# A change to a kernel

A Trainium2 kernel in raw Bass. Each change is traced through the code before it is run; then its result is given, and at the end why.

## The inputs

From the reference program:

~~~python
kernel_name = 'mk_gnn_resnorm_d1_gnn_r32_1c1727'
_drawn_inputs = setup_inputs
def setup_inputs(seed: int=0):
    np.random.seed(seed)
    _w = jnp.asarray
    def _rec_inputs():
        import jax
        import jax.numpy as jnp
        _gk = jax.random.key(seed)
        x = -0.001812 + 1 * jax.random.normal(jax.random.fold_in(_gk, 1), (3125, 32), jnp.float32)
        _s = jax.random.randint(jax.random.fold_in(_gk, 2), (25000,), 0, 3125, jnp.int32)
        _d = jax.random.randint(jax.random.fold_in(_gk, 3), (25000,), 0, 3125, jnp.int32)
        _loop = jnp.arange(3125, dtype=jnp.int32)
        src = jnp.concatenate([_s, _d, _loop])
        dst = jnp.concatenate([_d, _s, _loop])
        _o = jnp.argsort(dst, stable=True)
        src = src[_o]
        dst = dst[_o]
        edge_attr_10 = jax.random.uniform(jax.random.fold_in(_gk, 12), (53125, 10), jnp.float32, 0.0, 0.999998)
        edge_attr_3 = 0.00158508 + 0.999651 * jax.random.normal(jax.random.fold_in(_gk, 13), (53125, 3), jnp.float32)
        edge_weight = jax.random.uniform(jax.random.fold_in(_gk, 14), (53125,), jnp.float32, 0.0, 0.999997)
        return (x, src, dst, edge_attr_10, edge_attr_3, edge_weight)
    x, src, dst, edge_attr_10, edge_attr_3, edge_weight = _rec_inputs()
    def _L0_gnn_setup():
        import jax, jax.numpy as jnp
        import numpy as np
        SQRT3 = 3.0 ** 0.5
        def _mlp(emb, w1, w2):
            h = jax.nn.relu(emb @ w1 / jnp.sqrt(jnp.float32(w1.shape[0])))
            return h @ w2 / jnp.sqrt(jnp.float32(w2.shape[0]))
        key = jax.random.key(seed)
        ks = jax.random.split(key, 10)
        N, E = (10000, 5000)
        x = jax.random.normal(ks[0], (N, 32), jnp.float32)
        edge_src = jax.random.randint(ks[1], (E,), 0, N)
        edge_dst = jax.random.randint(ks[2], (E,), 0, N)
        edge_vec = jax.random.normal(ks[3], (E, 3), jnp.float32)
        emb = jax.random.uniform(ks[4], (E, 10), jnp.float32)
        norm = jax.random.uniform(ks[5], (E,), jnp.float32)
        fc1_w1 = jax.random.normal(ks[6], (10, 16), jnp.float32)
        fc1_w2 = jax.random.normal(ks[7], (16, 512), jnp.float32)
        fc2_w1 = jax.random.normal(ks[8], (10, 16), jnp.float32)
        fc2_w2 = jax.random.normal(ks[9], (16, 384), jnp.float32)
        return dict(x=x, edge_src=edge_src, edge_dst=edge_dst, edge_vec=edge_vec, emb=emb, norm=norm, num_nodes=N, fc1_w1=fc1_w1, fc1_w2=fc1_w2, fc2_w1=fc2_w1, fc2_w2=fc2_w2)
    _L0_gnn_all = _L0_gnn_setup()
    _L0_gnn_in = {k: v for k, v in _L0_gnn_all.items() if k in ('fc1_w1', 'fc1_w2', 'fc2_w1', 'fc2_w2')}
    del _L0_gnn_all
    return {'x': x, 'src': src, 'dst': dst, 'edge_attr_10': edge_attr_10, 'edge_attr_3': edge_attr_3, 'edge_weight': edge_weight, 'L0_gnn_fc1_w1': _L0_gnn_in['fc1_w1'], 'L0_gnn_fc1_w2': _L0_gnn_in['fc1_w2'], 'L0_gnn_fc2_w1': _L0_gnn_in['fc2_w1'], 'L0_gnn_fc2_w2': _L0_gnn_in['fc2_w2']}
def setup_inputs(seed=0):
    import zlib
    import numpy as np
    out = dict(_drawn_inputs(seed))
    spreads = {}
    factors = {}
    for name, (base, spread) in spreads.items():
        noise = np.random.default_rng([zlib.crc32(name.encode()), seed]).standard_normal(out[name].shape)
        drawn = base * np.exp(spread * noise) if base else spread * noise
        out[name] = jnp.asarray(drawn.astype(out[name].dtype))
    for name, factor in factors.items():
        out[name] = (out[name] * factor).astype(out[name].dtype)
    return out
~~~

## The kernel

This version passes the check below. Parts that the changes do not touch are left out, as marked.

~~~python
import math
from contextlib import ExitStack
import concourse.bass as bass
from concourse import mybir
F32 = mybir.dt.float32
BF16 = mybir.dt.bfloat16
I32 = mybir.dt.int32
ALU = mybir.AluOpType
ACT = mybir.ActivationFunctionType
AX = mybir.AxisListType
N = 3125
E = 53125
D = 32
P = 125
T = 5
BE = P * T
NB = E // BE
J = 16
W = 8
V1 = 16
V2 = 8
K1 = 6
K2 = 8
C1 = 4 * V1 * W
C2 = 6 * V2 * W
WIN = 64
HALF1 = 2
KS1 = K1 - 1
KS2 = K2 - 2
SLOTS = ((0, 0), (0, 1), (0, 2), (1, 0), (1, 1), (2, 0))
S = len(SLOTS)
NT = N // P
RING = 4
GROUPS = (((0, 2, 0), (2, 2, 2), (4, 1, 0)), ((0, 2, 2), (2, 2, 0), (4, 1, 2)))
NG = len(GROUPS[0])
SQRT3 = math.sqrt(3.0)
EPS = 1e-5
class Block:
    def __init__(self, turn, c):
        self.turn, self.c = turn, c
    def __add__(self, d):
        return Block(self.turn, self.c + d)
    def times(self, k, plus=0):
        if isinstance(self.turn, int):
            return k * (RING * self.turn + self.c) + plus
        return self.turn * (RING * k) + (k * self.c + plus)
    def turns(self, k, plus=0):
        return self.turn * k + (k * (self.c // RING) + plus)
    def pairs(self, k, plus=0):
        return self.turn * (RING // 2 * k) + (k * (self.c // 2) + plus)
    @property
    def known(self):
        return self.c if isinstance(self.turn, int) else min(max(self.c, RING), NB - RING)
    @property
    def real(self):
        return 0 <= self.c < NB or not isinstance(self.turn, int)
def program(nc, x, src, dst, emb, vec, weight, w11, w12, w21, w22, out):
    ctx = ExitStack()
    with ctx:
        def sb(name, shape, dt=F32):
            return ctx.enter_context(nc.sbuf_tensor(name, shape, dt))
        def sem(name):
            return ctx.enter_context(nc.semaphore(name))
        ident = sb("ident", [128, 128])
        iota_i = sb("iota_i", [P, P], I32)
        iota = sb("iota", [P, P])
        ones = sb("ones", [P, 1])
        slot_mask = sb("slot_mask", [S * J, 4])
        w2f = sb("w2f", [S * J, C1 + C2])
        w2part = [sb(f"w2part{n}", [S * J, C1 + C2], BF16) for n in range(3)]
        w2s = sb("w2s", [S * J, C1 + C2], BF16)
        w1bd = sb("w1bd", [T * 10, T, 2, J])
        ident_h = sb("ident_h", [P, P], BF16)
        rank_i = sb("rank_i", [WIN, 1], I32)
        rank = sb("rank", [WIN, 1])
        no_rows = sb("no_rows", [WIN, D])
        dst_b = sb("dst_b", [NB, BE], I32)
        dstf_b = sb("dstf_b", [NB, BE])
        wgt_b = sb("wgt_b", [NB, BE])
        n2_b = sb("n2_b", [NB, BE])
        nrm_b = sb("nrm_b", [NB, BE])
        inv_b = sb("inv_b", [NB, BE])
        place_b = sb("place_b", [NB, BE])
        ext = sb("ext", [NB, 4])
        misfits = sb("misfits", [1, 1], I32)
        bases = sb("bases", [1, NB], I32)
        geo_dram = nc.dram_tensor("geo_dram", (E, 5), F32, kind="Internal").ap()
        place_dram = nc.dram_tensor("place_dram", (E,), F32, kind="Internal").ap()
        x_dram = nc.dram_tensor("x_dram", (N + WIN, D), F32, kind="Internal").ap()
        src_r = [sb(f"src{n}", [P, T], I32) for n in range(RING)]
        dst_r = [sb(f"dst{n}", [P, T], I32) for n in range(RING)]
        emb_r = [sb(f"emb{n}", [P, T * 10]) for n in range(RING)]
        geo_r = [sb(f"geo{n}", [P, T, 5]) for n in range(RING)]
        x_r = [sb(f"x{n}", [P, T, 2, D]) for n in range(RING)]
        h_r = [sb(f"h{n}", [P, T, 2, J]) for n in range(2)]
        hp_r = [sb(f"hp{n}", [P, 2, T, S, J], BF16) for n in range(2)]
        ht_r = [[sb(f"ht{k}_{n}", [S * J, T * P], BF16) for n in range(2)] for k in range(2)]
        f1_r = [sb(f"f1_{n}", [P, T, K1, V1]) for n in range(2)]
        f2_r = [sb(f"f2_{n}", [P, T, K2, V2]) for n in range(2)]
        embt_r = [sb(f"embt{n}", [T * 10, P]) for n in range(2)]
        p1_r = [sb(f"p1_{n}", [P, T, K1, V1, W]) for n in range(2)]
        p2_r = [sb(f"p2_{n}", [P, T, K2, V2, W]) for n in range(2)]
        vec_b = p2_r[1][0:NB].rearrange("p t k u w -> p (t k u w)")[:, 0:3 * BE].rearrange("p (e k) -> p e k", k=3)
        geo_b = p1_r[1][0:NB].rearrange("p t k u w -> p (t k u w)")[:, 0:5 * BE].rearrange("p (e k) -> p e k", k=5)
        th_r = [sb(f"th{n}", [P, T, 2, W]) for n in range(2)]
        eo_r = [sb(f"eo{n}", [P, T, W + D]) for n in range(2)]
        oh_r = [sb(f"oh{n}", [P, T, WIN]) for n in range(2)]
        far = sb("far", [P, T, WIN])
        place_r = [sb(f"place{n}", [WIN, BE]) for n in range(2)]
        window_r = [sb(f"window{n}", [WIN, D]) for n in range(2)]
        far_t = sb("far_t", [WIN, T, P])
        oht_r = [sb(f"oht{n}", [WIN, T, P]) for n in range(2)]
        tmp1 = sb("tmp1", [P, T, 3, V1])
        tmp5 = sb("tmp5", [P, T, V1])
        tmp2 = sb("tmp2", [P, T, 3, W])
        tmp3 = sb("tmp3", [P, T, 3, W])
        tmp4 = sb("tmp4", [P, T, 3, W])
        acc = sb("acc", [D, N + WIN])
        eo_all = sb("eo_all", [P, NB, T * D])
        eo_s = sb("eo_s", [P, T, D])
        dst_all = sb("dst_all", [P, NB, T], I32)
        dst_w = sb("dst_w", [P, T])
        oh_w = sb("oh_w", [P, T, P])
        xn = sb("xn", [P, NT, D])
        yn = sb("yn", [P, NT, D])
        st = sb("st", [P, 6, NT])
        ps = ctx.enter_context(nc.psum_tensor("ps", [128, 8, 512], F32))
        embt_ps = ps[0:T * 10, 6, 0:P]
        h_ps = ps[0:P, 6, 128:128 + T * 2 * J]
        rows_ps = ps[0:P, 6, 288:288 + T * D].rearrange("p (t d) -> p t d", t=T)
        ht_ps = ps[0:S * J, 7, :].bitcast(BF16)[:, 0:T * (P + 1)].rearrange("r (t e) -> r t e", t=T)[:, :, 0:P]
        node_ps = ps[0:D, 7, 384:384 + WIN]
        sum1 = ps[0:P, 4, 0:T * KS1 * W].rearrange("p (t g w) -> p t g w", t=T, g=KS1)
        sum2 = ps[0:P, 5, 0:T * KS2 * W].rearrange("p (t g w) -> p t g w", t=T, g=KS2)
        w1_loaded = sem("w1_loaded")
        w2_loaded = sem("w2_loaded")
        bases_loaded = sem("bases_loaded")
        nodes_loaded = sem("nodes_loaded")
        vec_loaded = sem("vec_loaded")
        dst_loaded = sem("dst_loaded")
        weight_loaded = sem("weight_loaded")
        pool_consts = sem("pool_consts")
        zeroed = sem("zeroed")
        iota_ready = sem("iota_ready")
        ident_ready = sem("ident_ready")
        geo_copied = sem("geo_copied")
        w2_scaled = sem("w2_scaled")
        w2_part = sem("w2_part")
        w2_rest = sem("w2_rest")
        w2_ready = sem("w2_ready")
        setup_step = sem("setup_step")
        norm_ready = sem("norm_ready")
        geo_ready = sem("geo_ready")
        geo_stored = sem("geo_stored")
        misfit_parts = sem("misfit_parts")
        misfit_sum = sem("misfit_sum")
        misfits_ready = sem("misfits_ready")
        idx_loaded = [sem(f"idx_loaded{n}") for n in range(RING)]
        emb_loaded = [sem(f"emb_loaded{n}") for n in range(RING)]
        geo_loaded = [sem(f"geo_loaded{n}") for n in range(RING)]
        window_loaded = [sem(f"window_loaded{n}") for n in range(2)]
        place_ready = sem("place_ready")
        place_stored = sem("place_stored")
        x_stored = sem("x_stored")
        far_t_done = sem("far_t_done")
        oht_done = sem("oht_done")
        rows_done = sem("rows_done")
        rows_copied = sem("rows_copied")
        rows_final = [sem(f"rows_final{n}") for n in range(RING)]
        gathered = [sem(f"gathered{n}") for n in range(RING)]
        gather_turn = sem("gather_turn")
        embt_done = sem("embt_done")
# ... lines 173 to 214 left out
        HEAD = 5
        TURNS = (NB - 2 - HEAD) // RING
        def steps(eng, step, lead):
            for c in range(HEAD):
                step(Block(0, c))
            with eng.Fori(0, TURNS) as turn:
                for c in range(HEAD, HEAD + RING):
                    step(Block(turn, c))
            for c in range(HEAD + RING * TURNS, NB + lead):
                step(Block(0, c))
        def directions(b, v):
            return geo_r[b.c % RING][:, :, 0:3].unsqueeze(3).to_broadcast([P, T, 3, v])
        @block.sync
        def _(sp):
            def load(b):
                n = b.c % RING
                if b.known >= RING:
                    sp.wait_ge(gathered[n], b.turns(T * 16))
                    sp.wait_ge(rows_final[n], b.turns(T * 16))
                at = b.times(BE)
                sp.dma_start(src_r[n][:], src[bass.ds(at, BE)].rearrange("(p t) -> p t", t=T)).then_inc(idx_loaded[n], 16)
                sp.dma_start(dst_r[n][:], dst[bass.ds(at, BE)].rearrange("(p t) -> p t", t=T)).then_inc(idx_loaded[n], 16)
                if b.known >= RING:
                    sp.wait_ge(embt_done, b.times(1, 1 - RING))
                sp.dma_start(emb_r[n][:], emb[bass.ds(at, BE), :].rearrange("(p t) k -> p (t k)", t=T)).then_inc(emb_loaded[n], 16)
            def load_geo(b):
                n = b.c % RING
                if b.known >= RING:
                    sp.wait_ge(eo_done, b.times(1, 1 - RING))
                    sp.wait_ge(far_done, b.times(1, 1 - RING))
                sp.dma_start(geo_r[n][:], geo_dram[bass.ds(b.times(BE), BE), :].rearrange("(p t) k -> p t k", t=T)).then_inc(geo_loaded[n], 16)
            def load_window(b):
                n = b.c % 2
                if b.known >= 2:
                    sp.wait_ge(far_t_done, b.times(1, -1))
                    sp.wait_ge(rows_done, b.times(1, -1))
                sp.dma_start(place_r[n][:], place_dram[bass.ds(b.times(BE), BE)].unsqueeze(0)
                             .to_broadcast([WIN, BE])).then_inc(window_loaded[n], 16)
                base = sp.value_load(bases[0:1, bass.ds(b.times(1), 1)], min_val=0, max_val=N - 1)
                sp.dma_start(window_r[n][:], x_dram[bass.ds(base, WIN), :]).then_inc(window_loaded[n], 16)
            def keep(b):
                sp.wait_ge(eo_done, b.times(1, 1))
                sp.dma_start(eo_all[:, bass.ds(b.times(1), 1), :].rearrange("p b (t d) -> p (b t) d", t=T),
                             eo_r[b.c % 2][:, :, W:W + D]).then_inc(eo_kept[b.c % 2], 16)
# ... lines 259 to 264 left out
            sp.dma_start(bases[:], dst.rearrange("(b e) -> e b", b=NB)[0:1, :],
                         allow_slow_non_contiguous=True).then_inc(bases_loaded, 16)
            sp.dma_start(wgt_b[:], weight.rearrange("(b e) -> b e", b=NB)).then_inc(weight_loaded, 16)
            for t in range(T):
# ... lines 269 to 290 left out
            def step(b):
                if (b + 6).real:
                    load(b + 6)
                    load_window(b + 6)
                if (b + RING).real:
                    load_geo(b + RING)
                if b.real:
                    keep(b)
# ... lines 299 to 318 left out
        def _(pool):
            nc.gpsimd.memset(w1bd[:].rearrange("r t n j -> r (t n j)"), 0.0).then_inc(zeroed, 1)
            nc.gpsimd.memset(no_rows[:], 0.0).then_inc(zeroed, 1)
            nc.gpsimd.memset(ones[:], 1.0).then_inc(pool_consts, 1)
            nc.gpsimd.iota(iota_i[:], pattern=[[1, P]], base=0, channel_multiplier=0).then_inc(pool_consts, 1)
            nc.gpsimd.iota(rank_i[:], pattern=[[0, 1]], base=0, channel_multiplier=1).then_inc(pool_consts, 1)
# ... lines 325 to 328 left out
            def gathers(b, first, end):
                n = b.c % RING
                if first == 0:
                    pool.wait_ge(idx_loaded[n], b.turns(32, 32))
                    if b.known >= RING:
                        pool.wait_ge(f1_copied, b.times(5, 5 - 5 * RING))
                    pool.sem_inc(gather_turn, 1)
                for t in range(first, end):
                    nc.gpsimd.indirect_dma_start(
                        x_r[n][:, t, 0, :], None, x, bass.IndirectOffsetOnAxis(src_r[n][:, t:t + 1], axis=0)
                    ).then_inc(gathered[n], 16)
            def rows_at_destinations(b, general):
                n = b.c % RING
                if general:
                    pool.wait_ge(rows_copied, b.times(1, 1))
                    pool.sem_inc(gather_turn, 1)
                    for t in range(T):
                        nc.gpsimd.indirect_dma_start(
                            x_r[n][:, t, 1, :], None, x, bass.IndirectOffsetOnAxis(dst_r[n][:, t:t + 1], axis=0)
                        ).then_inc(rows_final[n], 16)
                else:
                    pool.sem_inc(rows_final[n], T * 16)
            def f1_make(b):
                n, f1 = b.c % RING, f1_r[b.c % 2]
                pool.wait_ge(geo_loaded[n], b.turns(16, 16))
                pool.wait_ge(f1_copied, b.times(5, 5))
                nc.gpsimd.tensor_tensor(tmp1[:], f1[:, :, 3:6, :], directions(b, V1), ALU.mult).then_inc(f1_step, 1)
                pool.wait_ge(f1_step, b.times(2, 1))
                nc.gpsimd.tensor_tensor(tmp5[:], tmp1[:, :, 0, :], tmp1[:, :, 1, :], ALU.add).then_inc(f1_step, 1)
                pool.wait_ge(f1_step, b.times(2, 2))
                nc.gpsimd.tensor_tensor(f1[:, :, 0, :], tmp5[:], tmp1[:, :, 2, :], ALU.add).then_inc(f1_made, 1)
            def h_rest(b, part):
                pool.wait_ge(part_ready[part], b.times(1, 1))
                slot = [n for n, (k, _) in enumerate(SLOTS) if k == part][0]
                h = h_r[b.c % 2][:]
                nc.gpsimd.tensor_tensor(h, h, hp_r[b.c % 2][:, :, :, slot, :].rearrange("p k t j -> p t k j"),
                                        ALU.subtract).then_inc(rest_ready, 1)
            def run(general):
                def step(b):
                    if (b + 3).real:
                        gathers(b + 3, 0, 1)
                    if (b + 1).real:
                        h_rest(b + 1, 1)
                        f1_make(b + 1)
                    if (b + 3).real:
                        gathers(b + 3, 1, 3)
                    if (b + 2).real:
                        h_rest(b + 2, 0)
                    if (b + 3).real:
                        gathers(b + 3, 3, T)
                    if (b + 2).real:
                        rows_at_destinations(b + 2, general)
# ... lines 381 to 386 left out
            with pool.If(flag):
                run(True)
            with pool.Else():
                run(False)
        @block.scalar
        def _(act):
            def slots(w):
                return w.unsqueeze(0).to_broadcast([S, J, w.shape[1]])
# ... lines 395 to 404 left out
            def f1_copies(b):
                n, f1 = b.c % RING, f1_r[b.c % 2]
                act.wait_ge(gathered[n], b.turns(T * 16, T * 16))
                act.wait_ge(rows_final[n], b.turns(T * 16, T * 16))
                if b.known >= 2:
                    act.wait_ge(p1_done, b.times(2 * NG, -2 * NG))
                xs = x_r[n][:]
                for k, of in ((1, xs[:, :, :, 0:8]), (2, xs[:, :, :, 0:8])) + tuple(
                        (3 + k, xs[:, :, :, 8 + k:D:3]) for k in range(3)):
                    nc.scalar.copy(f1[:, :, k, :].rearrange("p t (h u) -> p t h u", h=2), of).then_inc(f1_copied, 1)
            def one_hot(b):
                n = b.c % RING
                act.wait_ge(geo_loaded[n], b.turns(16, 16))
                if b.known >= 1:
                    act.wait_ge(oh_done, b.times(1))
                for t in range(T):
                    last = nc.scalar.activation(far[:, t, :], iota[:, 0:WIN], ACT.Abs, bias=geo_r[n][:, t, 3:4])
                last.then_inc(far_done, 1)
                act.wait_ge(far_done, b.times(1, 1))
                if b.known >= 2:
                    act.wait_ge(node_done, b.times(1, -1))
                nc.scalar.activation(oh_r[b.c % 2][:], far[:], ACT.Relu, scale=-1.0, bias=ones[:]).then_inc(oh_done, 1)
            def f2_copies(b):
                if b.known >= 2:
                    act.wait_ge(p2_done, b.times(2 * NG, -2 * NG))
                act.wait_ge(sum1_done, b.times(1, 1))
                nc.scalar.copy(f2_r[b.c % 2][:, :, 2:5, :],
                               sum1[:, :, 0:1, :].to_broadcast([P, T, 3, W])).then_inc(f2_copied, 1)
            def tanhs(b):
                if b.known >= 2:
                    act.wait_ge(eo_done, b.times(1, -1))
                act.wait_ge(sum2_done, b.times(1, 1))
                nc.scalar.activation(th_r[b.c % 2][:], sum2[:, :, 0:2, :], ACT.Tanh).then_inc(tanh_done, 1)
            def hidden(b):
                act.wait_ge(h_done, b.times(1, 1))
                if b.known >= 2:
                    act.wait_ge(part_ready[2], b.times(1, -1))
                nc.scalar.activation(h_r[b.c % 2][:].rearrange("p t n j -> p (t n j)"), h_ps, ACT.Relu,
                                     scale=1.0 / math.sqrt(10.0)).then_inc(h_ready, 1)
            def h_part(b, part):
                slots = [n for n, (k, _) in enumerate(SLOTS) if k == part]
                if part == 0:
                    act.wait_ge(h_ready, b.times(1, 1))
                    if b.known >= 2:
                        act.wait_ge(ht_done[1], b.times(1, -1))
                else:
                    act.wait_ge(rest_ready, b.times(2, part))
                hp, h = hp_r[b.c % 2], h_r[b.c % 2]
                for k in range(2):
                    last = nc.scalar.copy(hp[:, k, :, slots[0]:slots[-1] + 1, :],
                                          h[:, :, k, :].unsqueeze(2).to_broadcast([P, T, len(slots), J]))
                last.then_inc(part_ready[part], 1)
            def ht_copy(b, k):
                if b.known >= 2:
                    act.wait_ge((w1_done, w2_done)[k], b.times(NG, -NG))
                act.wait_ge(ht_done[k], b.times(1, 1))
                nc.scalar.copy(ht_r[k][b.c % 2][:].rearrange("r (t e) -> r t e", t=T), ht_ps).then_inc(ht_copied[k], 1)
            def embt_copy(b):
                if b.known >= 2:
                    act.wait_ge(h_done, b.times(1, -1))
                act.wait_ge(rows_done, b.times(1, 1))
                nc.scalar.copy(embt_r[b.c % 2][:], embt_ps).then_inc(embt_copied, 1)
            def destination_hot(b):
                n = b.c % 2
                act.wait_ge(window_loaded[n], b.pairs(32, 32))
                if b.known >= 1:
                    act.wait_ge(oht_done, b.times(1))
                nc.scalar.activation(far_t[:], place_r[n][:].rearrange("m (p t) -> m t p", t=T), ACT.Abs,
                                     bias=rank[:]).then_inc(far_t_done, 1)
                act.wait_ge(far_t_done, b.times(1, 1))
                if b.known >= 2:
                    act.wait_ge(rows_done, b.times(1, -1))
                nc.scalar.activation(oht_r[n][:], far_t[:], ACT.Relu, scale=-1.0, bias=ones[0:WIN, :]).then_inc(oht_done, 1)
            def rows_copy(b):
                act.wait_ge(rows_done, b.times(1, 1))
                nc.scalar.copy(x_r[b.c % RING][:, :, 1, :], rows_ps).then_inc(rows_copied, 1)
            def step(b):
                if (b + -1).real:
                    f2_copies(b + -1)
                if (b + 2).real:
                    embt_copy(b + 2)
                    rows_copy(b + 2)
                if (b + 1).real:
                    f1_copies(b + 1)
                    h_part(b + 1, 2)
                if (b + 2).real:
                    hidden(b + 2)
                    h_part(b + 2, 0)
                if (b + 1).real:
                    ht_copy(b + 1, 0)
                if (b + -2).real:
                    tanhs(b + -2)
                    one_hot(b + -2)
                if (b + 3).real:
                    destination_hot(b + 3)
                if (b + 1).real:
                    ht_copy(b + 1, 1)
                if (b + 2).real:
                    h_part(b + 2, 1)
# ... lines 504 to 519 left out
            act.wait_ge(var_ready, 1)
            nc.scalar.activation(st[:, 2, :], st[:, 1, :], ACT.Sqrt).then_inc(std_ready, 1)
        @block.vector
        def _(dve):
            setup = [0]
            def link(ins):
                setup[0] += 1
                ins.then_inc(setup_step, 1)
                dve.wait_ge(setup_step, setup[0])
            dve.wait_ge(pool_consts, 5)
            nc.vector.tensor_copy(ident_h[:], ident[0:P, 0:P]).then_inc(ident_ready, 1)
            nc.vector.tensor_copy(iota[:], iota_i[:]).then_inc(iota_ready, 1)
            rows = ident[0:S * J, 0:S * J].rearrange("p (s j) -> p s j", s=S)
            for n, (a, b, c) in enumerate(((0, 4, 3), (1, 5, 3), (2, 3, 1), (5, 6, 1))):
                link(nc.vector.tensor_reduce(slot_mask[:, n:n + 1], rows[:, a:b:c, :], AX.XY, ALU.add))
            link(nc.vector.tensor_tensor(slot_mask[:, 0:1], slot_mask[:, 0:1], slot_mask[:, 3:4], ALU.add))
            nc.vector.tensor_copy(rank[:], rank_i[:]).then_inc(iota_ready, 1)
            dve.wait_ge(dst_loaded, 16)
            link(nc.vector.tensor_copy(dstf_b[:], dst_b[:]))
            nc.vector.tensor_scalar(place_b[:], dstf_b[:], -1.0, dstf_b[:, 0:1], ALU.mult, ALU.add).then_inc(place_ready, 1)
            dve.wait_ge(vec_loaded, 16)
            link(nc.vector.tensor_tensor(geo_b[:, :, 0:3], vec_b, vec_b, ALU.mult))
            link(nc.vector.tensor_reduce(n2_b[:], geo_b[:, :, 0:3], AX.X, ALU.add))
            dve.wait_ge(place_ready, 1)
            link(nc.vector.tensor_reduce(ext[:, 0:1], place_b[:], AX.X, ALU.max))
            link(nc.vector.tensor_reduce(ext[:, 1:2], place_b[:], AX.X, ALU.min))
            link(nc.vector.tensor_scalar(ext[:, 0:1], ext[:, 0:1], 0.0, None, ALU.is_gt))
            link(nc.vector.tensor_scalar(ext[:, 1:2], ext[:, 1:2], 1.0 - WIN, None, ALU.is_lt))
            nc.vector.tensor_tensor(ext[:, 2:3], ext[:, 0:1], ext[:, 1:2], ALU.add).then_inc(misfit_parts, 1)
            dve.wait_ge(misfit_sum, 1)
            nc.vector.tensor_copy(misfits[:], ps[0:1, 5, 0:1]).then_inc(misfits_ready, 1)
            dve.wait_ge(norm_ready, 1)
            link(nc.vector.reciprocal(inv_b[:], nrm_b[:]))
            link(nc.vector.tensor_tensor(dstf_b[:], n2_b[:], inv_b[:], ALU.mult))
            link(nc.vector.tensor_tensor(dstf_b[:], dstf_b[:], inv_b[:], ALU.mult))
            link(nc.vector.tensor_scalar(dstf_b[:], dstf_b[:], -0.5, 1.5, ALU.mult, ALU.add))
            link(nc.vector.tensor_tensor(inv_b[:], inv_b[:], dstf_b[:], ALU.mult))
            dve.wait_ge(geo_copied, 2)
            nc.vector.tensor_tensor(geo_b[:, :, 0:3], vec_b, inv_b[:].unsqueeze(2).to_broadcast([NB, BE, 3]),
                                    ALU.mult).then_inc(geo_ready, 1)
            for n in range(2):
                dve.wait_ge(w2_part, n + 1)
                nc.vector.tensor_tensor(w2f[:], w2f[:], w2part[n][:], ALU.subtract).then_inc(w2_rest, 1)
            link(nc.vector.tensor_scalar(w2s[:], w2part[0][:], slot_mask[:, 0:1], None, ALU.mult))
            dve.wait_ge(w2_part, 3)
            for n in (1, 2):
                last = nc.vector.scalar_tensor_tensor(out=w2s[:], in0=w2part[n][:], scalar=slot_mask[:, n:n + 1],
                                                      in1=w2s[:], op0=ALU.mult, op1=ALU.add)
                if n == 1:
                    link(last)
            last.then_inc(w2_ready, 1)
            nc.vector.memset(acc[:], 0.0)
            def f2_make(b, part):
                f2, dirs = f2_r[b.c % 2], directions(b, W)
                if part == 0:
                    dve.wait_ge(f2_copied, b.times(1, 1))
                    nc.vector.tensor_tensor(tmp2[:], sum1[:, :, 1:2, :].to_broadcast([P, T, 3, W]), dirs,
                                            ALU.mult).then_inc(f2_step, 1)
                elif part == 1:
                    dve.wait_ge(f2_step, b.times(5, 1))
                    nc.vector.tensor_tensor(f2[:, :, 5:8, :], tmp2[:], sum1[:, :, 2:5, :], ALU.add).then_inc(f2_step, 1)
                elif part == 2:
                    dve.wait_ge(f2_step, b.times(5, 2))
                    nc.vector.tensor_tensor(tmp3[:], f2[:, :, 5:8, :], dirs, ALU.mult).then_inc(f2_step, 1)
                else:
                    dve.wait_ge(f2_step, b.times(5, 3))
                    for k in range(2):
                        nc.vector.tensor_reduce(f2[:, :, k, :], tmp3[:].rearrange("p t k u -> p t u k"), AX.X,
                                                ALU.add).then_inc(f2_step, 1)
            def times(wps, f, p):
                _, t, k, u, w = p.shape
                k_w = wps.shape[2]
                if k_w == k:
                    return nc.vector.tensor_tensor(p.rearrange("p t k u w -> p t (k u) w"),
                                                   wps.rearrange("p t k (u w) -> p t (k u) w", w=w),
                                                   f.rearrange("p t k u -> p t (k u)").unsqueeze(3).to_broadcast([P, t, k * u, w]),
                                                   ALU.mult)
                return nc.vector.tensor_tensor(p, wps.rearrange("p t k (u w) -> p t k u w", w=w).to_broadcast([P, t, k, u, w]),
                                               f.unsqueeze(4).to_broadcast([P, t, k, u, w]), ALU.mult)
            def products1(b, first, end):
                f1, p1 = f1_r[b.c % 2], p1_r[b.c % 2]
                dve.wait_ge(f1_made, b.times(1, 1))
                if b.known >= 2 and first == 0:
                    dve.wait_ge(sum1_done, b.times(1, -1))
                for n in range(first, end):
                    t, tiles, bank = GROUPS[0][n]
                    wps = ps[0:P, bank:bank + tiles, :].rearrange("p t (g v) -> p t g v", g=4)
                    dve.wait_ge(w1_done, b.times(NG, n + 1))
                    times(wps[:, :, 0:3], f1[:, t:t + tiles, 0:3], p1[:, t:t + tiles, 0:3]).then_inc(p1_done, 1)
                    times(wps[:, :, 3:4], f1[:, t:t + tiles, 3:6], p1[:, t:t + tiles, 3:6]).then_inc(p1_done, 1)
            def fold1(b):
                p1 = p1_r[b.c % 2]
                dve.wait_ge(p1_done, b.times(2 * NG, 2 * NG))
                vv, ss = (p1[:, :, k].rearrange("p t u w -> p t (u w)") for k in (0, 1))
                nc.vector.tensor_tensor(ss, ss, vv, ALU.add).then_inc(fold1_done, 1)
            def halve1(b):
                p1 = p1_r[b.c % 2]
                dve.wait_ge(fold1_done, b.times(1, 1))
                lo, hi = (p1[:, :, 1:K1, a:a + HALF1, :].rearrange("p t k u w -> p t k (u w)") for a in (0, V1 - HALF1))
                nc.vector.tensor_tensor(lo, lo, hi, ALU.add).then_inc(half1_done, 1)
            def products2(b, first, end):
                f2, p2 = f2_r[b.c % 2], p2_r[b.c % 2]
                if first == 0:
                    dve.wait_ge(f2_step, b.times(5, 5))
                    if b.known >= 2:
                        dve.wait_ge(sum2_done, b.times(1, -1))
                for n in range(first, end):
                    t, tiles, bank = GROUPS[1][n]
                    wps = ps[0:P, bank:bank + tiles, 0:C2].rearrange("p t (g v) -> p t g v", g=6)
                    dve.wait_ge(w2_done, b.times(NG, n + 1))
                    times(wps[:, :, 0:5], f2[:, t:t + tiles, 0:5], p2[:, t:t + tiles, 0:5]).then_inc(p2_done, 1)
                    times(wps[:, :, 5:6], f2[:, t:t + tiles, 5:8], p2[:, t:t + tiles, 5:8]).then_inc(p2_done, 1)
            def fold2(b):
                p2 = p2_r[b.c % 2]
                dve.wait_ge(p2_done, b.times(2 * NG, 2 * NG))
                vv, ss = (p2[:, :, k:k + 2].rearrange("p t k u w -> p t (k u w)") for k in (0, 2))
                nc.vector.tensor_tensor(ss, ss, vv, ALU.add).then_inc(fold2_done, 1)
            def output(b, part):
                eo, geo = eo_r[b.c % 2], geo_r[b.c % RING]
                if part == 0:
                    dve.wait_ge(tanh_done, b.times(1, 1))
                    nc.vector.tensor_tensor(tmp4[:], sum2[:, :, 2:3, :].to_broadcast([P, T, 3, W]), directions(b, W),
                                            ALU.mult).then_inc(out_step, 1)
                elif part == 1:
                    dve.wait_ge(out_step, b.times(3, 1))
                    nc.vector.tensor_tensor(tmp4[:], tmp4[:], sum2[:, :, 3:6, :], ALU.add).then_inc(out_step, 1)
                elif part == 2:
                    if b.known >= 2:
                        dve.wait_ge(node_done, b.times(1, -1))
                        dve.wait_ge(eo_kept[b.c % 2], b.pairs(16))
                    nc.vector.tensor_tensor(eo[:, :, 0:2 * W], th_r[b.c % 2][:].rearrange("p t k w -> p t (k w)"),
                                            geo[:, :, 4:5].to_broadcast([P, T, 2 * W]), ALU.mult).then_inc(out_step, 1)
                else:
                    dve.wait_ge(out_step, b.times(3, 3))
                    nc.vector.tensor_tensor(eo[:, :, 2 * W:].rearrange("p t (u k) -> p t k u", k=3), tmp4[:],
                                            eo[:, :, 0:W].unsqueeze(2).to_broadcast([P, T, 3, W]), ALU.mult).then_inc(eo_done, 1)
            def accumulate(b):
                base = dve.value_load(bases[0:1, bass.ds(b.times(1), 1)], min_val=0, max_val=N - 1)
                dve.wait_ge(node_done, b.times(1, 1))
                if b.known >= 1:
                    dve.wait_ge(acc_done, b.times(1))
                nodes = acc[:, bass.ds(base, WIN)]
                nc.vector.tensor_tensor(nodes, nodes, node_ps, ALU.add).then_inc(acc_done, 1)
            def step(b):
                if b.real:
                    products1(b, 0, 2)
                if (b + -3).real:
                    accumulate(b + -3)
                if b.real:
                    products1(b, 2, NG)
                if (b + -1).real:
                    f2_make(b + -1, 0)
                if b.real:
                    fold1(b)
                if (b + -1).real:
                    f2_make(b + -1, 1)
                if b.real:
                    halve1(b)
                if (b + -1).real:
                    f2_make(b + -1, 2)
                if (b + -1).real:
                    f2_make(b + -1, 3)
                if (b + -2).real:
                    output(b + -2, 0)
                if (b + -1).real:
                    products2(b + -1, 0, 1)
                if (b + -2).real:
                    output(b + -2, 1)
                if (b + -1).real:
                    products2(b + -1, 1, NG)
                if (b + -2).real:
                    output(b + -2, 2)
                if (b + -1).real:
                    fold2(b + -1)
                if (b + -2).real:
                    output(b + -2, 3)
            step(Block(0, -2))
            step(Block(0, -1))
            dve.wait_ge(bases_loaded, 16)
            steps(dve, step, 3)
            flag = dve.value_load(misfits[0:1, 0:1], min_val=0, max_val=2 * NB)
            with dve.If(flag):
                dve.wait_ge(fb_loaded, 16)
                dve.wait_ge(acc_done, NB)
                nc.vector.memset(acc[:], 0.0).then_inc(fb_step, 1)
                dve.wait_ge(fb_step, 1)
                with dve.Fori(0, NB) as i:
                    nc.vector.tensor_copy(dst_w[:], dst_all[:, bass.ds(i, 1), :].rearrange("p b t -> p (b t)")).then_inc(fb_step, 1)
                    nc.vector.tensor_copy(eo_s[:].rearrange("p t d -> p (t d)"),
                                          eo_all[:, bass.ds(i, 1), :].rearrange("p b n -> p (b n)")).then_inc(fb_step, 1)
                    dve.wait_ge(fb_step, i * (2 + 2 * NT) + 3)
                    dve.sem_inc(fb_turn, 1)
                    with dve.Fori(0, NT) as m:
                        nc.vector.tensor_tensor(oh_w[:], iota[:].unsqueeze(1).to_broadcast([P, T, P]),
                                                dst_w[:].unsqueeze(2).to_broadcast([P, T, P]), ALU.is_equal).then_inc(fb_oh, 1)
                        dve.wait_ge(fb_oh, i * NT + m + 1)
                        nc.vector.tensor_scalar(dst_w[:], dst_w[:], -float(P), None, ALU.add).then_inc(fb_step, 1)
                        dve.wait_ge(fb_mm, i * NT + m + 1)
                        nodes = acc[:, bass.ds(m * P, P)]
                        nc.vector.tensor_tensor(nodes, nodes, ps[0:D, 0, 0:P], ALU.add).then_inc(fb_step, 1)
                        dve.wait_ge(fb_step, i * (2 + 2 * NT) + m * 2 + 5)
                nc.vector.engine_nop().then_inc(sums_ready, 1)
            with dve.Else():
                dve.wait_ge(acc_done, NB)
                nc.vector.engine_nop().then_inc(sums_ready, 1)
            turned = [0]
            def chain(ins):
                turned[0] += 1
                ins.then_inc(ln_step, 1)
                dve.wait_ge(ln_step, turned[0])
            def wide(a):
                return a.unsqueeze(2).to_broadcast([P, NT, D])
            dve.wait_ge(nodes_loaded, 16)
            dve.wait_ge(nodes_turned, 1)
            chain(nc.vector.tensor_tensor(yn[:].rearrange("p m d -> p (m d)"), xn[:].rearrange("p m d -> p (m d)"),
                                          ps[0:P].rearrange("p b c -> p (b c)")[:, 0:NT * D], ALU.add))
            chain(nc.vector.tensor_reduce(st[:, 0, :], yn[:], AX.X, ALU.add))
            chain(nc.vector.tensor_scalar(st[:, 0, :], st[:, 0, :], 1.0 / D, None, ALU.mult))
            chain(nc.vector.tensor_tensor(yn[:], yn[:], wide(st[:, 0, :]), ALU.subtract))
            chain(nc.vector.tensor_tensor(xn[:], yn[:], yn[:], ALU.mult))
            chain(nc.vector.tensor_reduce(st[:, 5, :], xn[:], AX.X, ALU.add))
            nc.vector.tensor_scalar(st[:, 1, :], st[:, 5, :], 1.0 / D, EPS, ALU.mult, ALU.add).then_inc(var_ready, 1)
            dve.wait_ge(std_ready, 1)
            chain(nc.vector.reciprocal(st[:, 3, :], st[:, 2, :]))
            chain(nc.vector.tensor_tensor(st[:, 4, :], st[:, 3, :], st[:, 1, :], ALU.mult))
            chain(nc.vector.tensor_tensor(st[:, 4, :], st[:, 4, :], st[:, 3, :], ALU.mult))
            chain(nc.vector.tensor_scalar(st[:, 4, :], st[:, 4, :], -0.5, 1.5, ALU.mult, ALU.add))
            chain(nc.vector.tensor_tensor(st[:, 3, :], st[:, 3, :], st[:, 4, :], ALU.mult))
            nc.vector.tensor_tensor(yn[:], yn[:], wide(st[:, 3, :]), ALU.mult).then_inc(y_ready, 1)
        @block.tensor
        def _(pe):
            idn = ident[0:P, 0:P]
            pe.wait_ge(pool_consts, 5)
            def ht(b, k):
                pe.wait_ge(part_ready[2], b.times(1, 1))
                if k == 1:
                    pe.wait_ge(ht_copied[0], b.times(1, 1))
                elif b.known >= 1:
                    pe.wait_ge(ht_copied[1], b.times(1))
                if k == 0 and b.known >= 4:
                    pe.wait_ge(acc_done, b.times(1, -3))
                for t in range(T):
                    last = nc.tensor.transpose(ht_ps[:, t, :],
                                               hp_r[b.c % 2][:, k, t].rearrange("p s j -> p (s j)"), ident_h[:])
                last.then_inc(ht_done[k], 1)
            def w(b, k, n):
                if n == 0:
                    pe.wait_ge(ht_copied[k], b.times(1, 1))
                    if k == 0 and b.known == 0:
                        pe.wait_ge(w2_ready, 1)
                if k == 0 and n < 2 and b.known == 1:
                    pe.wait_ge(p1_done, 2 * NG)
                if n == 2:
                    pe.wait_ge((p1_done, p2_done)[k], b.times(2 * NG, 2))
                elif k == 0 and b.known >= 2:
                    pe.wait_ge(p2_done, b.times(2 * NG, 2 * (n + 2 - 2 * NG)))
                elif k == 1 and n == 0:
                    pe.wait_ge(p1_done, min_block(b + 1, 2 * NG, 4))
                elif k == 1:
                    pe.wait_ge(p1_done, min_block(b + 1, 2 * NG, 6))
                t, tiles, bank = GROUPS[k][n]
                cols = slice(0, C1) if k == 0 else slice(C1, C1 + C2)
                for i in range(tiles):
                    last = nc.tensor.matmul(ps[0:P, bank + i, 0:cols.stop - cols.start],
                                            ht_r[k][b.c % 2][:, P * (t + i):P * (t + i) + P], w2s[:, cols],
                                            start=True, stop=True)
                last.then_inc((w1_done, w2_done)[k], 1)
            def min_block(b, k, plus):
                return k * NB if isinstance(b.turn, int) and b.c >= NB else b.times(k, plus)
            def sums(u, left, p, dest):
                return nc.tensor.matmul(dest, idn, p[:, :, :, u, :], start=(u == 0), stop=(u == left - 1))
            def sum_1(b, u):
                left = V1 - HALF1
                if u == 0:
                    pe.wait_ge(half1_done, b.times(1, 1))
                    if b.known >= 1:
                        pe.wait_ge(f2_step, b.times(5, -3))
                last = sums(u, left, p1_r[b.c % 2][:, :, 1:K1], sum1)
                if u == left - 1:
                    last.then_inc(sum1_done, 1)
            def sum_2(b, u):
                if u == 0:
                    pe.wait_ge(fold2_done, b.times(1, 1))
                    if b.known == 0:
                        pe.wait_ge(misfits_ready, 1)
                    if b.known >= 1:
                        pe.wait_ge(out_step, b.times(3, -1))
                last = sums(u, V2, p2_r[b.c % 2][:, :, 2:K2], sum2)
                if u == V2 - 1:
                    last.then_inc(sum2_done, 1)
            def over_nodes(b):
                pe.wait_ge(oh_done, b.times(1, 1))
                pe.wait_ge(ht_copied[1], min_block(b + 3, 1, 1))
                pe.wait_ge(eo_done, b.times(1, 1))
                for t in range(T):
                    last = nc.tensor.matmul(node_ps, eo_r[b.c % 2][:, t, W:W + D], oh_r[b.c % 2][:, t, :],
                                            start=(t == 0), stop=(t == T - 1))
                last.then_inc(node_done, 1)
            def embt(b):
                n = b.c % RING
                pe.wait_ge(emb_loaded[n], b.turns(16, 16))
                if b.known >= 1:
                    pe.wait_ge(h_ready, b.times(1))
                nc.tensor.matmul(embt_ps, emb_r[n][:], idn, start=True, stop=True).then_inc(embt_done, 1)
            def rows(b):
                pe.wait_ge(window_loaded[b.c % 2], b.pairs(32, 32))
                pe.wait_ge(oht_done, b.times(1, 1))
                for t in range(T):
                    last = nc.tensor.matmul(rows_ps[:, t, :], oht_r[b.c % 2][:, t, :], window_r[b.c % 2][:],
                                            start=True, stop=True)
                last.then_inc(rows_done, 1)
            def first_layer(b):
                pe.wait_ge(embt_copied, b.times(1, 1))
                pe.wait_ge(rows_copied, b.times(1, 1))
                if b.known == 0:
                    pe.wait_ge(w1_loaded, 16 * 2 * T)
                nc.tensor.matmul(h_ps, embt_r[b.c % 2][:], w1bd[:].rearrange("r t n j -> r (t n j)"),
                                 start=True, stop=True).then_inc(h_done, 1)
            def step(b):
                def part(which, lo, hi):
                    if which == 1 and b.real:
                        for u in range(lo, hi):
                            sum_1(b, u)
                    if which == 2 and (b + -2).real:
                        for u in range(lo, hi):
                            sum_2(b + -2, u)
                if (b + 2).real:
                    embt(b + 2)
                    rows(b + 2)
                if (b + -3).real:
                    over_nodes(b + -3)
                part(2, 0, 2)
                if b.real:
                    w(b, 0, 2)
                part(2, 2, 4)
                if (b + 2).real:
                    first_layer(b + 2)
                if (b + -1).real:
                    w(b + -1, 1, 0)
                part(2, 4, 6)
                if (b + 1).real:
                    ht(b + 1, 0)
                part(2, 6, 8)
                if (b + -1).real:
                    w(b + -1, 1, 1)
                part(1, 0, 3)
                if (b + 1).real:
                    ht(b + 1, 1)
                part(1, 3, 6)
                if (b + -1).real:
                    w(b + -1, 1, 2)
                part(1, 6, 8)
                if (b + 1).real:
                    w(b + 1, 0, 0)
                part(1, 8, 11)
                if (b + 1).real:
                    w(b + 1, 0, 1)
                part(1, 11, V1 - HALF1)
            pe.wait_ge(misfit_parts, 1)
            nc.tensor.matmul(ps[0:1, 5, 0:1], ext[:, 2:3], ones[0:NB, :], start=True, stop=True).then_inc(misfit_sum, 1)
            step(Block(0, -2))
            pe.wait_ge(ident_ready, 1)
            step(Block(0, -1))
            steps(pe, step, 3)
            flag = pe.value_load(misfits[0:1, 0:1], min_val=0, max_val=2 * NB)
            with pe.If(flag):
                with pe.Fori(0, NB) as i:
                    with pe.Fori(0, NT) as m:
                        pe.wait_ge(fb_oh, i * NT + m + 1)
                        for t in range(T):
                            last = nc.tensor.matmul(ps[0:D, 0, 0:P], eo_s[:, t, :], oh_w[:, t, :],
                                                    start=(t == 0), stop=(t == T - 1))
                        last.then_inc(fb_mm, 1)
            with pe.Else():
                pe.nop()
            pe.wait_ge(sums_ready, 1)
            for m in range(NT):
                b, at = divmod(m * D, 512)
                last = nc.tensor.transpose(ps[0:P, b, at:at + D], acc[:, m:N:NT], ident[0:D, 0:D])
            last.then_inc(nodes_turned, 1)
def kernel(x, src, dst, edge_attr_10, edge_attr_3, edge_weight,
           L0_gnn_fc1_w1, L0_gnn_fc1_w2, L0_gnn_fc2_w1, L0_gnn_fc2_w2):
    import numpy as np
    import concourse.bacc as bacc
    from concourse.bass_utils import run_bass_kernel_spmd
    nc = bacc.Bacc("TRN2", target_bir_lowering=False, num_devices=1)
    given = {"x": x, "src": src, "dst": dst, "emb": edge_attr_10, "vec": edge_attr_3, "weight": edge_weight,
             "w11": L0_gnn_fc1_w1, "w12": L0_gnn_fc1_w2, "w21": L0_gnn_fc2_w1, "w22": L0_gnn_fc2_w2}
    arrays, args = {}, {}
    for name, a in given.items():
        a = np.ascontiguousarray(a)
        arrays[f"in_{name}"] = a
        args[name] = nc.dram_tensor(f"in_{name}", a.shape, mybir.dt.from_np(a.dtype), kind="ExternalInput").ap()
    args["out"] = nc.dram_tensor("out_y", (N, D), F32, kind="ExternalOutput").ap()
    program(nc, **args)
    r = run_bass_kernel_spmd(nc, [arrays], core_ids=[0])
    return r.results[0]["out_y"]
~~~

## The check

Each version is built for the chip and then run in the instruction-level simulator with its race detector on. The run must end, and the outputs must be finite and agree with the reference within bounds. A version can fail by a data race, a semaphore race, a deadlock, NaN or inf, wrong values, a read of memory that it has not written, or a refusal by the build. The simulator fills memory that was never written with NaN and refuses most reads of bytes that still belong to an earlier tile.

## Change 1, to the kernel above

~~~diff
--- before.py
+++ after.py
@@ -24,7 +24,7 @@
 C1 = 4 * V1 * W
 C2 = 6 * V2 * W
 WIN = 64
-HALF1 = 2
+HALF1 = 5
 KS1 = K1 - 1
 KS2 = K2 - 2
 SLOTS = ((0, 0), (0, 1), (0, 2), (1, 0), (1, 1), (2, 0))
@@ -662,13 +662,11 @@
                 nc.vector.tensor_tensor(nodes, nodes, node_ps, ALU.add).then_inc(acc_done, 1)
             def step(b):
                 if b.real:
-                    products1(b, 0, 2)
+                    products1(b, 0, NG)
+                if (b + -1).real:
+                    f2_make(b + -1, 0)
                 if (b + -3).real:
                     accumulate(b + -3)
-                if b.real:
-                    products1(b, 2, NG)
-                if (b + -1).real:
-                    f2_make(b + -1, 0)
                 if b.real:
                     fold1(b)
                 if (b + -1).real:
@@ -846,12 +844,11 @@
                 if (b + 2).real:
                     embt(b + 2)
                     rows(b + 2)
+                if b.real:
+                    w(b, 0, 2)
                 if (b + -3).real:
                     over_nodes(b + -3)
-                part(2, 0, 2)
-                if b.real:
-                    w(b, 0, 2)
-                part(2, 2, 4)
+                part(2, 0, 4)
                 if (b + 2).real:
                     first_layer(b + 2)
                 if (b + -1).real:
@@ -871,12 +868,10 @@
                 part(1, 6, 8)
                 if (b + 1).real:
                     w(b + 1, 0, 0)
-                part(1, 8, 11)
+                part(1, 8, 10)
                 if (b + 1).real:
                     w(b + 1, 0, 1)
-                part(1, 11, V1 - HALF1)
-            pe.wait_ge(misfit_parts, 1)
-            nc.tensor.matmul(ps[0:1, 5, 0:1], ext[:, 2:3], ones[0:NB, :], start=True, stop=True).then_inc(misfit_sum, 1)
+                part(1, 10, V1 - HALF1)
             step(Block(0, -2))
             pe.wait_ge(ident_ready, 1)
             step(Block(0, -1))
~~~

### Trace

1. Hunks in order.
 - `HALF1 = 5` (was 2): changes the slices of `halve1` in `p1_r`, the count of `sum_1` matmuls into `sum1` (bank 4), and the last `part` bound.
 - DVE `step`: `products1(b, 0, NG)` in one run, then `f2_make(b-1, 0)`, then `accumulate(b-3)`. Touches banks 0-4, `node_ps` (bank 7), `acc`, and the semaphores `p1_done`, `w1_done`, `f2_step`, `acc_done`.
 - PE `step`: `w(b, 0, 2)` (bank 0) moves ahead of `over_nodes(b-3)` (bank 7), and `sum_2` units 0 to 3 (bank 5) run in one part.
 - PE `step` tail: `part(1, 8, 10)` and `part(1, 10, V1 - HALF1)`.
 - PE prologue: `pe.wait_ge(misfit_parts, 1)` and the matmul into `ps[0:1, 5, 0:1]` with `.then_inc(misfit_sum, 1)` are removed.

2. Does the folding still cover all 16 rows of u? `halve1` takes `a in (0, V1 - HALF1)`, so lo is u 0..4 and hi is u 11..15. Five rows are added into five others, with no overlap. `sum_1` uses `left = V1 - HALF1` = 11, so u 0..10 is summed: 0-4 carry 11-15, and 5-10 are plain. All 16 rows are counted once.

3. Do the PE parts emit each u once? They are 0-3, 3-6, 6-8, 8-10, 10-11. u=0 has `start`, u=10 has `stop` and increments `sum1_done`. Eleven matmuls form one group in bank 4, and the interleaved `w` and `ht` matmuls go to banks 0-3 and 7. The group is not disturbed by another `first_mm` in its bank. For block b the DVE waits `sum1_done` before reuse as before. The count closes. Both halving operands have shape [125, 5, 5, 40], legal for a DVE `tensor_tensor` with SBUF inputs starting at partition 0.

4. Can `products1(b, 0, NG)` stall on PE? Group n=2 waits `w1_done >= 3b+3`. PE issues `w(b, 0, 2)` after `embt(b+2)` and `rows(b+2)`, and it waits `p1_done >= 6b+2`, which group 0 of the same DVE run supplies. At b=0: PE waits 2, DVE group 0 gives 2, PE writes bank 0, DVE group 2 reads it. At b=10: 62 against 60+2. `rows(12)` needs `oht_done >= 13`, which ACT issues in its step 9, as `destination_hot(b+3)`. None of these needs DVE step 10. No cycle is in this pair.

5. Is bank 0 free for `w(b, 0, 2)`? `GROUPS[0][2]` is `(4, 1, 0)`, one tile in bank 0; group 0 occupied banks 0-1. The wait for 6b+2 covers both products of group 0, the only readers of that bank. The Trainium skill's PSUM page asks for ordering by bank and quadrant, and this wait gives it. Group 1 is in banks 2-3 and may be read at the same time without a collision.

6. Does the later `accumulate(b-3)` cause a cycle with `ht(b+1, 0)`? `ht` waits `acc_done >= b-2`, met by `accumulate(b-3)` in DVE step b. Before it the DVE needs `w1_done` (supplied early in PE step b), `f2_copied >= b` and `node_done >= b-2`. `f2_copies(b-1)` is the first item of ACT step b and needs `sum1_done >= b`, from the end of PE step b-1. `node_done` comes from `over_nodes(b-3)`, which is ahead of `ht(b+1, 0)` in PE step b. Between them stands `w(b-1, 1, 0)`, waiting `p1_done >= 6b+4`, supplied by the second group of the DVE run. For b=10: 64, below the 66 that the run reaches. No cycle.

7. Is `node_ps` in bank 7 safe in the new order? `over_nodes(b-3)` waits `ht_copied[1] >= b+1`, so ACT has finished reading bank 7; `ht(b+1, 0)` waits for the DVE accumulation. Moving `w(b, 0, 2)` ahead does not touch bank 7. Where `ht(b+1, 0)` is emitted, the next write of `node_ps`, `over_nodes(b-2)`, lies a PE step later, behind that same `ht` wait; in the last steps, which have no `ht`, the `eo_done` wait of `over_nodes` covers the DVE accumulation before it. Early blocks: `b.known >= 4` applies from `ht(4, 0)` in step 3, where `accumulate(0)` gives `acc_done` = 1 = 4-3.

8. `sum_2(b-2)` units 0-3 wait `fold2_done >= b-1` and `out_step >= 3(b-2)-1`, both from DVE step b-1 or before. Joining the two parts leaves these satisfied. Closed for later blocks; for block 0 it also waits `misfits_ready`, taken up next.

9. The removed prologue. Who now raises `misfit_sum`? The DVE setup still has `nc.vector.tensor_tensor(ext[:, 2:3], ...).then_inc(misfit_parts, 1)` and directly `dve.wait_ge(misfit_sum, 1)`. The only printed increment of `misfit_sum` was `.then_inc(misfit_sum, 1)` on the removed matmul. The diff adds no replacement anywhere. Left-out lines are unchanged by the diff. A second increment there would have to pre-exist in the passing code, where it would let the DVE copy `ps[0:1, 5, 0:1]` before the matmul; nothing printed suggests it. So the semaphore stays 0 and the wait wants 1.

10. Follow the stall. DVE stops before `tensor_copy(misfits[:], ps[0:1, 5, 0:1])`, so `misfits_ready` stays 0. It also never reaches `geo_ready`, `w2_rest` or `w2_ready`. PE goes through `embt(0)`, `rows(0)` and `first_layer(0)` in step -2 if its loads arrive; at `w(0, 0, 0)` in step -1 it would need `pe.wait_ge(w2_ready, 1)`, raised only by the DVE's `last.then_inc(w2_ready, 1)`. PE stops there at the latest. Pool's `f1_make(0)` and ACT's `one_hot(0)` need `geo_loaded`, whose source `geo_b` waits on DVE's final product. No engine can release DVE.

11. Does removing the PE wait expose an earlier race? PE prologue work writes bank 6 (`embt_ps`, `rows_ps`, `h_ps`) behind `pool_consts`, `emb_loaded`, `window_loaded` and `oht_done`. `place_b` was written before `misfit_parts`, but `rows` gets its data through `window_loaded` and ACT's `oht_done`. `first_layer(0)` waits `embt_copied`, `rows_copied` and `w1_loaded`. No printed access relied on `misfit_parts` alone. The bank 5 word unwritten by PE would be read only after the wait that never passes, so an unwritten read is not reached.

12. Weighing. The new `HALF1` and both reorderings close on their counts. The lost producer of `misfit_sum` is certain on every schedule: DVE sits at its setup wait while PE, Pool and ACT wait on what DVE would make. The forecast is a hang in setup, before any output.

Verdict before the run: it deadlocks (chance of passing: 2 in 100).

### Result

The version deadlocked.

~~~text
DeadlockException: Deadlock detected!
simulate(): machine quiescent with 23 timeline(s) still parked — deadlock:
  core 0 I-118: parked on SemWait { wait: SyncWait { sync_type: semaphore, id: 118, ant_name: Some("geo_ready"), wait_mode: sem_ge_imm, wait_value: Some(1), wait_reg: None }, receive_overhead_ns: 0 }
  core 0 I-1715: parked on SemWait { wait: SyncWait { sync_type: semaphore, id: 160, ant_name: Some("rest_ready"), wait_mode: sem_ge_imm, wait_value: Some(1), wait_reg: None }, receive_overhead_ns: 8 }
  core 0 I-2518: parked on SemWait { wait: SyncWait { sync_type: semaphore, id: 121, ant_name: Some("misfit_sum"), wait_mode: sem_ge_imm, wait_value: Some(1), wait_reg: None }, receive_overhead_ns: 7 }
[cut]
~~~

## Trying a fix

Step 9 found this fault. The message parks one timeline on `misfit_sum` with wait value 1, the DVE's setup wait, and another on `geo_ready` with value 1, which step 10 places behind it. The list is cut after three of 23. The repair must restore the matmul that raises `misfit_sum`, behind `misfit_parts`.

~~~diff
--- before.py
+++ after.py
@@ -873,4 +873,6 @@
                     w(b + 1, 0, 1)
                 part(1, 10, V1 - HALF1)
+            pe.wait_ge(misfit_parts, 1)
+            nc.tensor.matmul(ps[0:1, 5, 0:1], ext[:, 2:3], ones[0:NB, :], start=True, stop=True).then_inc(misfit_sum, 1)
             step(Block(0, -2))
             pe.wait_ge(ident_ready, 1)
~~~

The matmul again follows `misfit_parts` and raises `misfit_sum` once, so the DVE can copy the sum and go on to `geo_ready` and `w2_ready`. It stands before `step(Block(0, -2))`, as in the passing version, and `sum_2` of block 0 still waits for `misfits_ready` before bank 5 is rewritten. The risk is a second fault in the new `HALF1` or in the reordered steps, which the hang kept from running; their counts and waits close on recount. Chance of passing: 88 in 100.

The patched version passed the check.

The run confirms the restored pair: setup proceeds, the run ends and the values agree in the simulator; it was not run on a chip. The patch cures the fault and takes back only the deletion of the wait and matmul: `HALF1 = 5` and both reorderings stay. The pair could likely also stand after `step(Block(0, -2))`, whose PE work uses bank 6 and not bank 5; that depends on left-out lines and is untested.

## Why change 1 failed

The rule comes from the code: a wait passes only if some engine issues the increments it counts. Before the change, the PE prologue's `misfit_parts` wait and matmul supplied both the sum in `ps[0:1, 5, 0:1]` and the increment.

The `rest_ready` wait fits ACT in `h_part(0, 1)`, with Pool likely held before `pool.If(flag)`, since DVE never writes `misfits`.

On a chip. A chip would hang as well. The Trainium skill's page on debugging hangs lists an unsatisfiable semaphore wait as a usual cause. Not run there.

The trace in hindsight. The forecast was right, by the right cause. Step 9 decided it, and step 10's chain to `geo_ready` agrees with the message.

Step 5 is false in "the only readers of that bank": `products2` also reads bank 0, through `(2, 2, 0)` in `GROUPS[1]`. For b of 2 and more, `w(b, 0, 0)` has already waited for `p2_done` of 6b-8, which covers those reads of block b-2.

Step 9 rested in part on left-out lines, where a second increment could have stood; the message settles that none arrived. The pass of the patched version, which keeps `HALF1 = 5` and both reorderings, agrees in the simulator with the conclusions of steps 2 to 8.

To carry over. When a change to a kernel deletes instructions, list each semaphore those instructions incremented and check that the increments that remain still satisfy every wait on it, on whichever engine and in whichever part of the code the wait stands.
